# A change to a kernel

A Trainium2 kernel in Tile for eight cores. Each change is traced through the code before it is run; then its result is given, and at the end why.

## The inputs

From the reference program:

~~~python
kernel_name = 'mk_macaron_d1_jaxref_r4_713f3a'
~~~

The reference program's inputs, by name, type and shape, before any split over the cores:

~~~text
L0_attn_x: bfloat16 [8, 512, 256]
L0_attn_Wqkv: bfloat16 [4, 768, 256]
L0_attn_bqkv: bfloat16 [4, 768]
L0_attn_Wo: bfloat16 [4, 256, 256]
L0_attn_bo: bfloat16 [4, 256]
L0_ffn_Wc: bfloat16 [256, 32, 4]
L0_ffn_bc: bfloat16 [32, 4]
L0_ffn_W1: bfloat16 [32, 4, 256, 32]
L0_ffn_b1: bfloat16 [32, 4, 32]
L0_ffn_W2: bfloat16 [32, 4, 256, 32]
L0_ffn_b2: bfloat16 [32, 4, 256]
~~~

## The kernel

This version passes the check below. Lines that stand in the diff are not repeated here, as marked.

~~~python
from concourse import mybir
from concourse.masks import make_identity
from concourse.libnrt import PhysicalAddress, logical_to_physical_core_id
from concourse.replica_groups import get_dma_mask_from_physical
CH = ("core_a", "core_b", "hbm")
BF = mybir.dt.bfloat16
F32 = mybir.dt.float32
ALU = mybir.AluOpType
ACTF = mybir.ActivationFunctionType
AX = mybir.AxisListType
ENG = mybir.EngineType
def input_shard_spec():
    return {
        "L0_attn_x": (CH, None, None),
        "L0_ffn_W1": (CH, None, None, None),
        "L0_ffn_W2": (CH, None, None, None),
        "L0_attn_Wqkv": (("core_a", "core_b"), "hbm", None),
        "L0_attn_Wo": (("core_a", "core_b"), "hbm", None),
    }
def kernel(tc, ins, outs):
    nc = tc.nc
    x = ins["L0_attn_x"]
    out = outs[0]
    with (
        tc.sbuf_pool(name="per", bufs=1) as per,
        tc.sbuf_pool(name="wk", bufs=2) as wk,
        tc.psum_pool(name="ps", bufs=1) as ps,
    ):
        turn = {"A": 0, "B": 0}
        ring = {"A": ("S", "T"), "B": ("Q", "C", "K", "C")}
        nbuf = {"S": 2, "T": 2, "C": 2, "Q": 1, "K": 1}
        def bank(tag, dt=F32, shape=None):
            shape = shape or ([128, 512] if dt == F32 else [128, 1024])
            if tag in turn:
                r = ring[tag]
                t = r[turn[tag] % len(r)]
                turn[tag] += 1
# ... lines 38 to 43 stand in the diff
        nc.scalar.dma_start(out=xb[:], in_=x[0].rearrange("(k p) d -> p k d", p=128))
        wc = per.tile([128, 2, 128], BF, name="wc")
        nc.sync.dma_start(out=wc[:], in_=ins["L0_ffn_Wc"][:, :, :].rearrange("(h p) e s -> p h (e s)", p=128))
        w2s = per.tile([128, 16, 64], BF, name="w2s")
        nc.sync.dma_start(out=w2s[:], in_=ins["L0_ffn_W2"][:, :, :, :].rearrange("e s (p h) f -> p (e s) (h f)", h=2))
        tieL = per.tile([3, 128], BF, name="tieL")
# ... lines 50 to 59 stand in the diff
        ident = per.tile([128, 128], BF, name="ident")
        warm = per.tile([1, 1], F32, name="warm")
        nc.vector.memset(warm[:], 0.0)
        nc.scalar.activation(warm[:], warm[:], ACTF.Exp)
        mhalf = per.tile([128, 1], F32, name="mhalf")
        nc.vector.memset(mhalf[:], -0.5)
        pmat = per.tile([128, 4, 128], BF, name="pmat")
        nc.vector.memset(pmat[:], 0.0)
        tieF = per.tile([3, 32], F32, name="tieF")
        tieV = per.tile([3, 32], F32, name="tieV")
        tieH = per.tile([3, 32], BF, name="tieH")
        tieR = per.tile([3, 32], BF, name="tieR")
        masks = per.tile([128, 2], F32, name="masks")
        auxm = per.tile([128, 2], F32, name="auxm")
# ... lines 74 to 80 stand in the diff
        x1 = per.tile([128, 4, 256], F32, name="x1")
        x2 = per.tile([128, 4, 256], F32, name="x2")
        xaT = per.tile([128, 2, 4, 128], BF, name="xaT")
# ... lines 84 to 139 stand in the diff
                    for h in range(2):
                        nc.tensor.transpose(pt[:, (e * 2 + h) * 128:(e * 2 + h + 1) * 128],
                                            w2r[:, e, h].rearrange("p s f -> p (s f)"), ident[:])
                nc.scalar.copy(w2m[:].rearrange("q e (p h) -> q e h p", h=2),
                               pt[:].rearrange("q (e h p) -> q e h p", e=4, h=2))
                incs.append(send(1, W2, w2m[:].rearrange("p a b -> p (a b)")))
                wam = per.tile([128, 4, 2, 128], BF, name="wam")
                pt = bank("A", BF)
                for c in range(4):
# ... lines 149 to 211 stand in the diff
                        nc.tensor.matmul(gb[k][j][:, h, :], xn[32 * j:32 * j + 32, k, h::2],
                                         perm[32 * j:32 * j + 32, k, :], start=True, stop=True)
# ... lines 214 to 257 stand in the diff
                        nc.tensor.matmul(rb[:, e8 * 64:(e8 + 1) * 64], W2v[:, e, 128 * h:128 * h + 128],
# ... lines 259 to 269 stand in the diff
                    for j in range(4):
                        nc.tensor.transpose(tb[:, (h * 4 + j) * 128:(h * 4 + j + 1) * 128], rpT[h][:, 4 * k + j, :], ident[:])
                rp[k] = wk.tile([128, 2, 4, 128], BF, name="rp", tag="rp", bufs=4)
# ... lines 273 to 312 stand in the diff
                    nc.tensor.matmul(o, WAv[:, R_, c, h, :], xaT[:, h, i, :], start=(h == 0), stop=(h == 1))
            qkb[i] = (qb, kb)
        def kq_out(i):
            qb, kb = qkb[i]
            q0 = wk.tile([128, 2, 2, 128], BF, name="q0", tag="q0", bufs=3)
            kx = wk.tile([128, 2, 2, 128], BF, name="kx", tag="kx", bufs=4)
            for u in range(2):
                nc.scalar.activation(kx[:, u].rearrange("p b t -> p (b t)"), kb[:, 0:256], ACTF.Identity,
                                     bias=auxm[:, u:u + 1], scale=masks[:, u:u + 1])
                nc.vector.scalar_tensor_tensor(q0[:, u], qb[:], masks[:, u:u + 1],
                                               bqm[:, u, :, i:i + 1].to_broadcast([128, 2, 128]), ALU.mult, ALU.add)
# ... lines 324 to 346 stand in the diff
                nc.vector.tensor_reduce(mpads[i][:, :, 32 * r + 16:32 * r + 16 + 129:128].rearrange("p u b -> p b u"),
                                        s1[i, w][r2][:].rearrange("p (b u k) -> p b u k", b=2, u=2), AX.X, ALU.max, negate=True)
        def shift(i):
            mts[i] = bank("C", BF, [128, 512])
            for u in range(2):
                for b in range(2):
                    nc.tensor.transpose(mts[i][:, (u * 2 + b) * 128:(u * 2 + b + 1) * 128],
                                        mpads[i][:, u, 16 * u + b * 128:16 * u + b * 128 + 128], ident[:])
        def shift_out(i):
# ... lines 356 to 370 stand in the diff
                    for u in range(2):
                        sl = (b * 2 + u) * 128
                        hd = 8 * b + 2 * r + u
                        nc.tensor.matmul(obs[i][:, hd, :], pTs[i, r][:, sl:sl + 128], vps[i][:, hd, :], start=True, stop=True)
        def weigh_out(i):
            ob = obs[i]
            rc = wk.tile([128, 16], F32, name="rc", tag="rc")
            nc.vector.reciprocal(rc[:], ob[:, :, 16])
            o = wk.tile([128, 16, 16], BF, name="o", tag="o")
            nc.vector.tensor_tensor(o[:], ob[:, :, 0:16], rc[:].unsqueeze(2).to_broadcast([128, 16, 16]), ALU.mult)
            os_[i] = o
        def turn_o(i):
            ot = bank("C", BF, [128, 256])
            for h in range(2):
                nc.tensor.transpose(ot[:, h * 128:(h + 1) * 128], os_[i][:, 8 * h:8 * h + 8, :].rearrange("p a b -> p (a b)"), ident[:])
            oT = wk.tile([128, 2, 128], BF, name="oT", tag="oT")
            nc.scalar.copy(oT[:].rearrange("p h m -> p (h m)"), ot[:])
            oTs[i] = oT
        def project(i):
            ybs[i] = bank("C", shape=[128, 256])
            for h in range(2):
                nc.tensor.matmul(ybs[i][:].rearrange("p (c e) -> p c e", c=2), oTs[i][:, h, :], WAv[:, 2 * i:2 * i + 2, 3, h, :],
                                 start=(h == 0), stop=(h == 1))
        def project_out(i):
            nc.scalar.copy(Y[:, i, :], ybs[i][:])
# ... lines 396 to 427 stand in the diff
                nc.tensor.matmul(ub[k][:], pmat[r, i, :], Y[r, i, :], start=False, stop=(i == 3))
        def residual(k):
# ... lines 430 to 436 stand in the diff
                    rank = arm.logical % 8
                    phys = [logical_to_physical_core_id(arm.logical - rank + r, arm.node_id_4) for r in range(8)]
                    mask = [get_dma_mask_from_physical(p, phys[0]) for p in phys]
                    if rank:
                        pa = PhysicalAddress.from_phys(phys[0])
                        cc.remote_dma(ys[j][:, rank, :], ym[j][:], remote_sem=cc.sems[j], pid=pa.pnc, routing_id=pa.rid,
                                      dma_engine_mask=mask[rank])
                    else:
                        cc.wait_inc(cc.sems[j], sum(m.bit_count() for m in mask[1:]), acquire=[ys[j][:]])
            with tc.If(pid == 0):
# ... lines 447 to 449 stand in the diff
~~~

## The check

Each version is built for the chip and then run in the instruction-level simulator with its race detector on. The run must end, and the outputs must be finite and agree with the reference within bounds. A version can fail by a data race, a semaphore race, a deadlock, NaN or inf, wrong values, a read of memory that it has not written, or a refusal by the build. The simulator fills memory that was never written with NaN and refuses most reads of bytes that still belong to an earlier tile. Tile gives a tile its slot at its first write; tiles of one tag take their slots in the order in which the code first writes them, while other ready work may be reordered; a deadlock over slots is found when the kernel is built.

## Change 1, to the kernel above

~~~diff
--- before.py
+++ after.py
@@ -38,6 +38,8 @@
                 tag = t
             return ps.tile(shape, dt, name="bk" + tag, tag=tag, bufs=nbuf[tag])
         pid = nc.sync.partition_id()
+        order = tc.manual_schedule(engines={ENG.PE, ENG.DVE, ENG.Activation, ENG.Pool})
+        order.__enter__()
         w1s = per.tile([128, 16, 64], BF, name="w1s")
         nc.sync.dma_start(out=w1s[:], in_=ins["L0_ffn_W1"][:, :, :, :].rearrange("e s (p h) f -> p (e s) (h f)", h=2))
         xb = per.tile([128, 4, 256], BF, name="xb")
@@ -50,10 +52,16 @@
         nc.vector.memset(tieL[:], 1.0)
         nc.sync.dma_start(out=tieL[0:1, :], in_=ins["L0_ffn_bc"][:, :].rearrange("e s -> (e s)").unsqueeze(0))
         was = per.tile([128, 4, 256], BF, name="was")
+        nc.sync.dma_start(out=was[:, 0:3, :], in_=ins["L0_attn_Wqkv"][0].rearrange("(c p) d -> p c d", p=128))
+        nc.scalar.dma_start(out=was[:, 3, :], in_=ins["L0_attn_Wo"][0])
         b1 = per.tile([32, 128], BF, name="b1")
+        nc.sync.dma_start(out=b1[:], in_=ins["L0_ffn_b1"][:, :, :].rearrange("e s f -> e (s f)"))
         b2 = per.tile([128, 256], BF, name="b2")
+        nc.sync.dma_start(out=b2[:], in_=ins["L0_ffn_b2"][:, :, :].rearrange("e s d -> (e s) d"))
         bqkv = per.tile([4, 768], BF, name="bqkv")
+        nc.scalar.dma_start(out=bqkv[:], in_=ins["L0_attn_bqkv"][:, :])
         bo = per.tile([128, 256], BF, name="bo")
+        nc.scalar.dma_start(out=bo[:], in_=ins["L0_attn_bo"][:, :].unsqueeze(0).to_broadcast([32, 4, 256]))
         W1 = per.tile([128, 8, 1024], BF, name="W1")
         W2 = per.tile([128, 8, 1024], BF, name="W2")
         WA = per.tile([128, 8, 1024], BF, name="WA")
@@ -74,7 +82,8 @@
         ablk = per.tile([128, 32, 4, 16], BF, name="ablk")
         dmask = per.tile([128, 64], BF, name="dmask")
         sel = per.tile([128, 32, 4], BF, name="sel")
-        onesel = per.tile([4, 4, 128], BF, name="onesel")
+        bvD = per.tile([128, 2, 4, 128], BF, name="bvD")
+        bop = per.tile([128, 256], BF, name="bop")
         bqm = per.tile([128, 2, 2, 4], F32, name="bqm")
         mpads = [per.tile([128, 2, 272], BF, name=f"mpad{j}") for j in range(4)]
         vps = [per.tile([128, 16, 17], BF, name=f"vp{j}") for j in range(4)]
@@ -84,56 +93,75 @@
         Y = per.tile([128, 4, 256], BF, name="Y")
         ym = [per.tile([128, 256], BF, name=f"ym{j}") for j in range(4)]
         ys = [per.tile([128, 8, 256], BF, name=f"ys{j}") for j in range(4)]
-        def layernorm(src, xn, k, on_act=False):
+        lns = {}
+        def ln_stats(src, k):
             st = wk.tile([128, 6], F32, name="st", tag="st", bufs=4)
             nc.vector.bn_stats(st[:], src[:, k, :])
-            mv = wk.tile([128, 2], F32, name="mv", tag="mv", bufs=4)
+            mv = wk.tile([128, 2], F32, name="mv", tag="mv", bufs=5)
             nc.vector.bn_aggr(mv[:], st[:])
             ve = wk.tile([128, 1], F32, name="ve", tag="ve", bufs=4)
             nc.vector.tensor_scalar(ve[:], mv[:, 1:2], 1e-5, None, ALU.add)
-            rs = wk.tile([128, 1], F32, name="rs", tag="rs", bufs=4)
+            rs = wk.tile([128, 1], F32, name="rs", tag="rs", bufs=5)
             nc.gpsimd.tensor_tensor(rs[:], ve[:], mhalf[:], ALU.pow)
-            if on_act:
-                nb = wk.tile([128, 1], F32, name="nb", tag="nb", bufs=4)
-                nc.vector.scalar_tensor_tensor(nb[:], mv[:, 0:1], -1.0, rs[:], ALU.mult, ALU.mult)
-                nc.scalar.activation(xn[:, k, :], src[:, k, :], ACTF.Identity, bias=nb[:], scale=rs[:])
-            else:
-                nc.vector.tensor_scalar(xn[:, k, :], src[:, k, :], mv[:, 0:1], rs[:], ALU.subtract, ALU.mult)
+            lns[k] = (mv, rs)
+        def ln_dve(src, xn, k):
+            mv, rs = lns[k]
+            nc.vector.tensor_scalar(xn[:, k, :], src[:, k, :], mv[:, 0:1], rs[:], ALU.subtract, ALU.mult)
+        def ln_act(src, xn, k):
+            mv, rs = lns[k]
+            nb = wk.tile([128, 1], F32, name="nb", tag="nb", bufs=4)
+            nc.vector.scalar_tensor_tensor(nb[:], mv[:, 0:1], -1.0, rs[:], ALU.mult, ALU.mult)
+            nc.scalar.activation(xn[:, k, :], src[:, k, :], ACTF.Identity, bias=nb[:], scale=rs[:])
         def transposed(xn, k):
             pt = bank("B", BF, [128, 2, 128])
             for h in range(2):
                 nc.tensor.transpose(pt[:, h, :], xn[:, k, h * 128:(h + 1) * 128], ident[:])
             return pt
         xn1 = wk.tile([128, 4, 256], BF, name="xn", tag="xn")
-        with tc.manual_schedule(engines={ENG.Pool}):
-            make_identity(nc, ident[:])
-            nc.gpsimd.iota(tieF[:], pattern=[[1, 32]], base=0, channel_multiplier=0, allow_small_or_imprecise_dtypes=True)
-            for k in range(4):
-                v = pmat[32 * k:32 * k + 32]
-                nc.gpsimd.affine_select(out=v, in_=v, compare_op=ALU.not_equal, fill=1.0, base=0,
-                                        pattern=[[-1, 4], [1, 128]], channel_multiplier=-4)
-            w1m = per.tile([128, 4, 2, 4, 32], BF, name="w1m")
-            nc.vector.tensor_copy(w1m[:].rearrange("p e h s f -> p e s h f"),
-                                  w1s[:].rearrange("p (e s) (h f) -> p e s h f", s=4, h=2))
+        make_identity(nc, ident[:])
+        nc.gpsimd.iota(tieF[:], pattern=[[1, 32]], base=0, channel_multiplier=0, allow_small_or_imprecise_dtypes=True)
+        for k in range(4):
+            v = pmat[32 * k:32 * k + 32]
+            nc.gpsimd.affine_select(out=v, in_=v, compare_op=ALU.not_equal, fill=1.0, base=0,
+                                    pattern=[[-1, 4], [1, 128]], channel_multiplier=-4)
+        nc.vector.memset(dmask[:], 0.0)
+        for s in range(4):
+            nc.vector.memset(dmask[32 * s:32 * s + 32, 16 * s:16 * s + 16], 1.0)
+        nc.vector.tensor_scalar(tieV[:], tieF[:], 1e-6 / 31.0, None, ALU.mult)
+        nc.vector.tensor_copy(tieH[:], tieV[:])
+        nc.vector.tensor_sub(tieR[:], tieV[:], tieH[:])
+        nc.vector.tensor_copy(tieR[0:2, :], tieH[0:2, :])
+        nc.vector.memset(tieR[0:1, :], 1.0)
+        idv = ident[:].rearrange("p (r q c) -> p q r c", r=4, q=2)
+        for q in range(2):
+            nc.vector.tensor_reduce(masks[:, q:q + 1], idv[:, q], AX.XY, ALU.add)
+            nc.vector.tensor_reduce(auxm[:, q:q + 1], idv[:, 1 - q, :, 0:1], AX.XY, ALU.add)
+        for k in range(4):
+            s = slice(32 * k, 32 * k + 32)
+            nc.vector.tensor_copy(sel[s], ident[s, 32 * k:32 * k + 4].unsqueeze(1).to_broadcast([32, 32, 4]))
+        nc.vector.memset(ablk[:], 0.0)
+        w1m = per.tile([128, 4, 2, 4, 32], BF, name="w1m")
+        nc.vector.tensor_copy(w1m[:].rearrange("p e h s f -> p e s h f"),
+                              w1s[:].rearrange("p (e s) (h f) -> p e s h f", s=4, h=2))
+        W1v = W1[:].rearrange("p r (e h q) -> p (r e) h q", e=4, h=2)
+        W2v = W2[:].rearrange("p r (e d) -> p (r e) d", e=4)
+        WAv = WA[:].rearrange("p r (c h q) -> p r c h q", c=4, h=2)
+        def startup_tail():
             with tc.collective(replica_groups=[list(range(8))], shared_outs=[W1[:], W2[:], WA[:]], sems=3) as cc:
                 def send(j, dst, src):
                     return cc.remote_dma_broadcast_einops(dst[:], src, remote_sem=cc.sems[j], repeat="R p f -> S p R f")
                 incs = [send(0, W1, w1m[:].rearrange("p a b c d -> p (a b c d)"))]
-                late = [(was[:, 0:3, :], ins["L0_attn_Wqkv"][0].rearrange("(c p) d -> p c d", p=128), was[0:1, 0, 0:1]),
-                        (was[:, 3, :], ins["L0_attn_Wo"][0], was[0:1, 3, 0:1]),
-                        (b1[:], ins["L0_ffn_b1"][:, :, :].rearrange("e s f -> e (s f)"), b1[0:1, 0:1]),
-                        (b2[:], ins["L0_ffn_b2"][:, :, :].rearrange("e s d -> (e s) d"), b2[0:1, 0:1]),
-                        (bqkv[:], ins["L0_attn_bqkv"][:, :], bqkv[0:1, 0:1]),
-                        (bo[:], ins["L0_attn_bo"][:, :].unsqueeze(0).to_broadcast([32, 4, 256]), bo[0:1, 0:1])]
-                for d, i, t in late:
-                    nc.vector.tensor_copy(t, w1m[0:1, 0, 0, 0, 0:1])
-                for d, i, t in late:
-                    nc.sync.dma_start(out=d, in_=i)
-                for k in range(4):
-                    layernorm(xb, xn1, k)
+                ln_stats(xb, 0)
+                ln_stats(xb, 1)
+                ln_dve(xb, xn1, 0)
+                ln_stats(xb, 2)
+                ln_dve(xb, xn1, 1)
+                ln_stats(xb, 3)
+                ln_dve(xb, xn1, 2)
                 w2r = per.tile([128, 4, 2, 4, 32], BF, name="w2r")
                 nc.vector.tensor_copy(w2r[:].rearrange("p e h s f -> p e s h f"),
                                       w2s[:].rearrange("p (e s) (h f) -> p e s h f", s=4, h=2))
+                ln_dve(xb, xn1, 3)
                 w2m = per.tile([128, 4, 256], BF, name="w2m")
                 pt = bank("A", BF)
                 for e in range(4):
@@ -149,63 +177,49 @@
                     for h in range(2):
                         nc.tensor.transpose(pt[:, (c * 2 + h) * 128:(c * 2 + h + 1) * 128],
                                             was[:, c, h * 128:(h + 1) * 128], ident[:])
-                nc.scalar.copy(wam[:].rearrange("q c h p -> q (c h p)"), pt[:])
+                nc.vector.tensor_copy(wam[:].rearrange("q c h p -> q (c h p)"), pt[:])
+                nc.gpsimd.memset(bvD[:], 0.0)
                 incs.append(send(2, WA, wam[:].rearrange("p a b c -> p (a b c)")))
                 for d, inc, sem in zip((W1, W2, WA), incs, cc.sems):
                     cc.wait_inc(sem, inc, acquire=[d[:]])
             for j in range(4):
                 nc.gpsimd.memset(mpads[j][:], 0.0)
                 nc.gpsimd.memset(vps[j][:], 1.0)
-        W1v = W1[:].rearrange("p r (e h q) -> p (r e) h q", e=4, h=2)
-        W2v = W2[:].rearrange("p r (e d) -> p (r e) d", e=4)
-        WAv = WA[:].rearrange("p r (c h q) -> p r c h q", c=4, h=2)
-        nc.vector.tensor_scalar(tieV[:], tieF[:], 1e-6 / 31.0, None, ALU.mult)
-        nc.vector.tensor_copy(tieH[:], tieV[:])
-        nc.vector.tensor_sub(tieR[:], tieV[:], tieH[:])
-        nc.vector.tensor_copy(tieR[0:2, :], tieH[0:2, :])
-        nc.vector.memset(tieR[0:1, :], 1.0)
-        nc.vector.memset(dmask[:], 0.0)
-        for s in range(4):
-            nc.vector.memset(dmask[32 * s:32 * s + 32, 16 * s:16 * s + 16], 1.0)
-        nc.vector.memset(ablk[:], 0.0)
-        idv = ident[:].rearrange("p (r q c) -> p q r c", r=4, q=2)
-        for q in range(2):
-            nc.vector.tensor_reduce(masks[:, q:q + 1], idv[:, q], AX.XY, ALU.add)
-            nc.vector.tensor_reduce(auxm[:, q:q + 1], idv[:, 1 - q, :, 0:1], AX.XY, ALU.add)
-        for k in range(4):
-            s = slice(32 * k, 32 * k + 32)
-            nc.vector.tensor_copy(sel[s], ident[s, 32 * k:32 * k + 4].unsqueeze(1).to_broadcast([32, 32, 4]))
-        nc.vector.tensor_copy(onesel[:], ident[0:4, 0:4].unsqueeze(2).to_broadcast([4, 4, 128]))
-        def ffn(src, dst, xn=None, pre=None, post=None):
-            normed = xn is not None
-            if not normed:
-                xn = wk.tile([128, 4, 256], BF, name="xn", tag="xn")
+            pb = bank("A", BF, [128, 4, 4])
+            for j, g in enumerate((0, 1, 4, 5)):
+                nc.tensor.transpose(pb[:, j, :], bqkv[0:4, g * 128:(g + 1) * 128], ident[0:4, 0:4])
+            for u in range(2):
+                nc.vector.tensor_scalar(bqm[:, u], pb[:, 0:2, :], masks[:, u:u + 1], None, ALU.mult)
+            for i in range(4):
+                nc.vector.tensor_copy(bvD[:, :, i, i::32], pb[:, 2:4, i:i + 1].to_broadcast([128, 2, 4]))
+        startup_tail()
+        def ffn(src, dst, xn, pre=None, post=None):
+            normed = pre is None
             permT = wk.tile([128, 512], BF, name="permT", tag="permT")
             perm = wk.tile([128, 4, 128], BF, name="perm", tag="perm")
             G = wk.tile([128, 2, 128, 16], BF, name="G", tag="G", bufs=1)
-            wb, gb = {}, {}
-            def route(k):
-                if not normed:
-                    pre(k)
-                    layernorm(src, xn, k)
+            wb, gb, xnT, ib = {}, {}, {}, {}
+            def turn(k):
                 wb[k] = bank("B")
                 pt = wb[k][:, 0:128].bitcast(BF)
                 for h in range(2):
                     nc.tensor.transpose(pt[:, h * 128:(h + 1) * 128], xn[:, k, h * 128:(h + 1) * 128], ident[:])
-                xnT = wk.tile([128, 2, 128], BF, name="xnT", tag="xnT", bufs=4)
-                nc.scalar.copy(xnT[:].rearrange("p h t -> p (h t)"), pt)
+                xnT[k] = wk.tile([128, 2, 128], BF, name="xnT", tag="xnT", bufs=4)
+                nc.scalar.copy(xnT[k][:].rearrange("p h t -> p (h t)"), pt)
+            def logits(k):
                 lg = wb[k][:, 128:256].rearrange("p (n t) -> p n t", t=32)
                 nc.tensor.matmul(lg, tieL[:], tieR[:].unsqueeze(1).to_broadcast([3, 4, 32]), start=True, stop=False)
                 for h in range(2):
-                    nc.tensor.matmul(lg, wc[:, h, :], xnT[:, h, :], start=False, stop=(h == 1))
+                    nc.tensor.matmul(lg, wc[:, h, :], xnT[k][:, h, :], start=False, stop=(h == 1))
                 mx = wk.tile([128, 4], F32, name="mx", tag="mx", bufs=4)
                 nc.vector.tensor_reduce(mx[:], lg, AX.X, ALU.max)
                 nc.vector.tensor_tensor(permT[:, 128 * k:128 * k + 128].rearrange("p (n t) -> p n t", t=32), lg,
                                         mx[:].unsqueeze(2).to_broadcast([128, 4, 32]), ALU.is_equal)
-            def gather(k):
+            def choose(k):
                 pp = wb[k][:, 256:320].bitcast(BF)
                 nc.tensor.transpose(pp, permT[:, k * 128:(k + 1) * 128], ident[:])
                 nc.scalar.copy(perm[:, k, :], pp)
+            def gather(k):
                 gb[k] = [bank("A", shape=[128, 2, 128]) for _ in range(4)]
                 for h in range(2):
                     for j in range(4):
@@ -214,44 +228,72 @@
             def spread(k):
                 for j in range(4):
                     o = G[:, :, :, 4 * k + j]
-                    if (normed and j % 2) or (not normed and (k < 3 or j % 2)):
+                    if j % 2:
                         nc.scalar.copy(o, gb[k][j][:])
                     else:
                         nc.vector.tensor_copy(o, gb[k][j][:])
-            route(0)
-            route(1)
+            def bias(eb):
+                ib[eb] = bank("B")
+                nc.tensor.matmul(ib[eb][:], b1[:], ident[0:32, 8 * eb:8 * eb + 8].unsqueeze(2).to_broadcast([32, 8, 64]),
+                                 start=True, stop=False)
+            def pre_a(k):
+                if not normed:
+                    pre(k)
+                    ln_stats(src, k)
+            def pre_b(k):
+                if not normed:
+                    ln_act(src, xn, k)
+            pre_a(0)
+            pre_a(1)
+            pre_b(0)
+            turn(0)
+            pre_a(2)
+            pre_b(1)
+            turn(1)
+            pre_a(3)
+            logits(0)
+            pre_b(2)
+            turn(2)
+            choose(0)
+            logits(1)
+            pre_b(3)
+            turn(3)
             gather(0)
-            route(2)
+            choose(1)
+            bias(0)
+            logits(2)
             spread(0)
             gather(1)
-            route(3)
+            choose(2)
+            bias(1)
+            logits(3)
             spread(1)
             gather(2)
+            choose(3)
+            bias(2)
             spread(2)
             gather(3)
+            bias(3)
             spread(3)
             for eb in range(4):
-                ib = bank("B")
-                nc.tensor.matmul(ib[:], b1[:], ident[0:32, 8 * eb:8 * eb + 8].unsqueeze(2).to_broadcast([32, 8, 64]),
-                                 start=True, stop=False)
                 for e8 in range(8):
                     e = eb * 8 + e8
                     for h in range(2):
-                        nc.tensor.matmul(ib[:, e8 * 64:(e8 + 1) * 64], W1v[:, e, h, :],
+                        nc.tensor.matmul(ib[eb][:, e8 * 64:(e8 + 1) * 64], W1v[:, e, h, :],
                                          G[:, h, 4 * e:4 * e + 4, :].rearrange("p s n -> p (s n)"),
                                          start=False, stop=(h == 1 and e8 == 7))
                 if eb % 2:
-                    iv = ib[:].rearrange("p (e s n) -> p e s n", e=8, s=4)
+                    iv = ib[eb][:].rearrange("p (e s n) -> p e s n", e=8, s=4)
                     for s in range(4):
                         nc.scalar.activation(ablk[32 * s:32 * s + 32, eb * 8:eb * 8 + 8, s, :],
                                              iv[32 * s:32 * s + 32, :, s, :], ACTF.Relu)
                 else:
                     nc.vector.scalar_tensor_tensor(ablk[:, eb * 8:eb * 8 + 8].rearrange("p e s n -> p e (s n)"),
-                                                   ib[:].rearrange("p (e q) -> p e q", e=8), 0.0,
+                                                   ib[eb][:].rearrange("p (e q) -> p e q", e=8), 0.0,
                                                    dmask[:].unsqueeze(1).to_broadcast([128, 8, 64]), ALU.max, ALU.mult)
             rpT = [wk.tile([128, 16, 128], BF, name=f"rpT{h}", tag=f"rpT{h}", bufs=1) for h in range(2)]
-            for h in range(2):
-                for eb in range(4):
+            for eb in range(4):
+                for h in range(2):
                     rb = bank("A" if h == 0 else "B")
                     for e8 in range(8):
                         e = eb * 8 + e8
@@ -259,11 +301,11 @@
                                          ablk[:, e].rearrange("p s n -> p (s n)"), start=True, stop=True)
                     o = rpT[h][:, :, eb * 32:eb * 32 + 32].rearrange("p n e -> p e n")
                     i = rb[:].rearrange("p (e n) -> p e n", n=16)
-                    if eb % 2 or (h == 1 and eb == 2):
+                    if h:
                         nc.scalar.copy(o, i)
                     else:
                         nc.vector.tensor_copy(o, i)
-            rp = {}
+            rp, sb = {}, {}
             def back(k):
                 tb = bank("A", BF)
                 for h in range(2):
@@ -273,40 +315,58 @@
                 cp = nc.scalar.copy if k % 2 else nc.vector.tensor_copy
                 cp(rp[k][:].rearrange("p h j d -> p (h j d)"), tb[:])
             def scatter(k):
-                sb = bank("B", shape=[128, 256])
-                nc.tensor.matmul(sb[:], permT[:, 128 * k:128 * k + 128], b2[:], start=True, stop=False)
+                sb[k] = bank("B", shape=[128, 256])
+                nc.tensor.matmul(sb[k][:], permT[:, 128 * k:128 * k + 128], b2[:], start=True, stop=False)
                 for h in range(2):
                     for j in range(4):
                         n = 4 * k + j
-                        nc.tensor.matmul(sb[32 * j:32 * j + 32, 128 * h:128 * h + 128], permT[:, 32 * n:32 * n + 32],
+                        nc.tensor.matmul(sb[k][32 * j:32 * j + 32, 128 * h:128 * h + 128], permT[:, 32 * n:32 * n + 32],
                                          rp[k][:, h, j, :], start=False, stop=(h == 1))
-                nc.vector.scalar_tensor_tensor(dst(k), sb[:], 0.5, src[:, k, :], ALU.mult, ALU.add)
-            for t in range(6):
-                if t < 4:
-                    back(t)
-                if 0 <= t - 1 < 4:
-                    scatter(t - 1)
-                if t >= 2 and post:
-                    post(t - 2)
+            def add(k):
+                nc.vector.scalar_tensor_tensor(dst(k), sb[k][:], 0.5, src[:, k, :], ALU.mult, ALU.add)
+                if post:
+                    post(k, 0)
+            back(0)
+            back(1)
+            scatter(0)
+            back(2)
+            add(0)
+            scatter(1)
+            back(3)
+            add(1)
+            scatter(2)
+            add(2)
+            scatter(3)
+            add(3)
+            if post:
+                for k in range(4):
+                    post(k, 1)
         xna = wk.tile([128, 4, 256], BF, name="xn", tag="xn")
-        def before_attention(k):
-            layernorm(x1, xna, k, on_act=True)
+        def before_attention(k, part):
+            if part == 0:
+                ln_stats(x1, k)
+                if k:
+                    ln_act(x1, xna, k - 1)
+                if k == 3:
+                    ln_act(x1, xna, 3)
+                return
             pt = transposed(xna, k)
             for h in range(2):
                 o = xaT[:, h, :, 32 * k:32 * k + 32].rearrange("p i m -> p m i")
                 i = pt[:, h, :].rearrange("p (m i) -> p m i", i=4)
                 nc.scalar.copy(o, i)
         ffn(xb, lambda k: x1[:, k, :], xn1, post=before_attention)
-        pb = bank("A", BF, [128, 2, 4])
-        for g in range(2):
-            nc.tensor.transpose(pb[:, g, :], bqkv[0:4, g * 128:(g + 1) * 128], ident[0:4, 0:4])
-        for u in range(2):
-            nc.vector.tensor_scalar(bqm[:, u], pb[:], masks[:, u:u + 1], None, ALU.mult)
+        pbo = bank("A", shape=[128, 256])
+        for i in range(4):
+            for h in range(2):
+                nc.tensor.matmul(pbo[:].rearrange("p (c e) -> p c e", c=2), bvD[:, h, i, :], WAv[:, 2 * i:2 * i + 2, 3, h, :],
+                                 start=(i == 0 and h == 0), stop=(i == 3 and h == 1))
+        nc.vector.tensor_tensor(bop[:], pbo[:], bo[:], ALU.add)
         qkb, q0s, kxs, q2s, pTs, obs, s1, s2, mts, os_, oTs, ybs = ({} for _ in range(12))
         def kq(i):
             qb = bank("Q", shape=[128, 2, 128])
             kb = bank("K")
-            for g in (2, 3, 0, 1):
+            for g in range(4):
                 R_, c = 2 * i + g // 3, g % 3
                 for h in range(2):
                     o = qb[:, g, :] if g < 2 else kb[:, (g - 2) * 128:(g - 1) * 128]
@@ -324,23 +384,25 @@
             q0s[i], kxs[i] = q0, kx
         def val(i):
             vb = qkb[i][1][:, 256:512]
-            nc.tensor.matmul(vb, onesel[:, i, :], bqkv[:, 512:768], start=True, stop=False)
             for h in range(2):
                 nc.tensor.matmul(vb.rearrange("p (c e) -> p c e", c=2), xaT[:, h, i, :], WAv[:, 2 * i + 1, 1:3, h, :],
-                                 start=False, stop=(h == 1))
+                                 start=(h == 0), stop=(h == 1))
         def val_out(i):
             nc.scalar.copy(vps[i][:, :, 0:16], qkb[i][1][:, 256:512].rearrange("p (h e) -> p h e", e=16))
-        def scores(tag, w, lhs, rhs):
-            sb = [bank(tag) for _ in range(2)]
+        def scores(f, w, g, v):
+            jobs = []
+            if 0 <= f < 4:
+                s1[f, w] = [bank("S") for _ in range(2)]
+                jobs += [(s1[f, w][r], 2 * w + r, q0s[f], kxs[f]) for r in range(2)]
+            if 0 <= g < 4:
+                s2[g, v] = [bank("T") for _ in range(2)]
+                jobs += [(s2[g, v][r], 2 * v + r, kxs[g], q2s[g]) for r in range(2)]
             for b in range(2):
                 for u in range(2):
                     sl = (b * 2 + u) * 128
-                    for r in range(2):
-                        p = 32 * (2 * w + r)
-                        nc.tensor.matmul(sb[r][:, sl:sl + 128], lhs[p:p + 32, u, b, :], rhs[p:p + 32, u, b, :], start=True, stop=True)
-            return sb
-        def first(i, w):
-            s1[i, w] = scores("S", w, q0s[i], kxs[i])
+                    for sb, r, lhs, rhs in jobs:
+                        p = slice(32 * r, 32 * r + 32)
+                        nc.tensor.matmul(sb[:, sl:sl + 128], lhs[p, u, b, :], rhs[p, u, b, :], start=True, stop=True)
         def first_out(i, w):
             for r2 in range(2):
                 r = 2 * w + r2
@@ -356,15 +418,13 @@
             q2 = wk.tile([128, 2, 2, 128], BF, name="q2", tag="q2")
             nc.vector.tensor_tensor(q2[:].rearrange("p u b t -> p (u b t)"), mts[i][:], q0s[i][:].rearrange("p u b t -> p (u b t)"), ALU.add)
             q2s[i] = q2
-        def second(i, w):
-            s2[i, w] = scores("T", w, kxs[i], q2s[i])
         def second_out(i, w):
             for r2 in range(2):
                 pT = wk.tile([128, 512], BF, name="pT", tag="pT", bufs=6)
                 nc.scalar.activation(pT[:], s2[i, w][r2][:], ACTF.Exp, scale=0.25)
                 pTs[i, 2 * w + r2] = pT
         def weigh(i, w):
-            if w == 0:
+            if i not in obs:
                 obs[i] = bank("C", shape=[128, 16, 17])
             for r in (2 * w, 2 * w + 1):
                 for b in range(2):
@@ -396,32 +456,36 @@
         def at(f, i, *a):
             if 0 <= i < 4:
                 f(i, *a)
-        with tc.manual_schedule(engines={ENG.PE, ENG.DVE, ENG.Activation}):
-            for c in range(-2, 5):
-                at(kq, c + 2)
-                at(second_out, c, 0)
-                at(first_out, c + 1, 0)
-                at(kq_out, c + 2)
-                at(project_out, c - 1)
-                at(second, c, 1)
-                at(first, c + 1, 1)
-                at(weigh, c, 0)
-                at(first_out, c + 1, 1)
-                at(second_out, c, 1)
-                at(val, c + 2)
-                at(val_out, c + 2)
-                at(weigh, c, 1)
-                at(shift, c + 1)
-                at(weigh_out, c)
-                at(shift_out, c + 1)
-                at(first, c + 2, 0)
-                at(turn_o, c)
-                at(second, c + 1, 0)
-                at(project, c)
+        at(kq, 0)
+        at(kq_out, 0)
+        at(val, 0)
+        at(val_out, 0)
+        at(kq, 1)
+        for c in range(-2, 4):
+            scores(c + 2, 0, c, 1)
+            at(first_out, c + 2, 0)
+            at(second_out, c, 1)
+            at(kq_out, c + 3)
+            at(project, c - 1)
+            at(project_out, c - 1)
+            scores(c + 2, 1, c, 0)
+            at(first_out, c + 2, 1)
+            at(second_out, c, 0)
+            at(val, c + 3)
+            at(val_out, c + 3)
+            at(weigh, c, 1)
+            at(weigh, c, 0)
+            at(kq, c + 4)
+            at(shift, c + 2)
+            at(shift_out, c + 2)
+            at(weigh_out, c)
+            at(turn_o, c)
+        project(3)
+        project_out(3)
         ub = [bank("A", shape=[128, 256]) for _ in range(4)]
         for k in range(4):
             r = slice(32 * k, 32 * k + 32)
-            nc.tensor.matmul(ub[k][:], sel[r].rearrange("p a b -> p (a b)"), bo[r], start=True, stop=False)
+            nc.tensor.matmul(ub[k][:], sel[r].rearrange("p a b -> p (a b)"), bop[r], start=True, stop=False)
         for i in range(4):
             for k in range(4):
                 r = slice(32 * k, 32 * k + 32)
@@ -430,7 +494,8 @@
             nc.vector.scalar_tensor_tensor(x2[:, k, :], ub[k][:], 0.25, x1[:, k, :], ALU.mult, ALU.add)
         ov = out[:, :, :].rearrange("r (k p) d -> p r k d", p=128)
         with tc.collective(replica_groups=[list(range(8))], shared_outs=[t[:] for t in ys], sems=4) as cc:
-            ffn(x2, lambda k: ym[k][:], pre=residual)
+            xn2 = wk.tile([128, 4, 256], BF, name="xn", tag="xn")
+            ffn(x2, lambda k: ym[k][:], xn2, pre=residual)
             cc.wait_entry_barrier(synchronizes=[t[:] for t in ys])
             for j in range(4):
                 for arm in tc.SwitchCoreId([ENG.Pool], n=128):
@@ -447,3 +512,4 @@
                 for j in range(4):
                     nc.sync.dma_start(out=ov[:, 0, j, :], in_=ym[j][:])
                     nc.sync.dma_start(out=ov[:, 1:8, j, :], in_=ys[j][:, 1:8, :])
+        order.__exit__(None, None, None)
~~~

### Trace

**Step 1. The hunks in order.**
- One `tc.manual_schedule` over PE, DVE, Activation and Pool is entered after `pid` and exited on the last line. The two smaller ones go.
- `was`, `b1`, `b2`, `bqkv`, `bo` are loaded early on the sync and scalar queues. The token copies that delayed them go.
- `onesel` goes; `bvD` [128,2,4,128] and `bop` [128,256] come.
- `layernorm` splits into `ln_stats`, `ln_dve`, `ln_act`; `mv` and `rs` get 5 buffers.
- DVE setup moves before the sends. The `wam` copy moves to DVE. `pb` becomes [128,4,4] and fills `bqm` and `bvD`.
- `ffn` is reordered: `turn`, `logits`, `choose`, `gather`, `bias`, `spread`; the reload loop is eb-outer; `add` is split off.
- `pbo` folds the v bias into `bop`; `val` loses its bias matmul.
- `scores` serves two phases at once; the attention loop is rewritten; `xn2` is allocated by the caller.

**Step 2. What fixed order demands.** With four engines in program order, all their streams are projections of one serial order. A cycle then needs a tile whose first write precedes, in that serial order, the last access of the tile that holds its slot. So each tag is walked serially.

**Step 3. Startup.** Pool runs identity, iota, the `pmat` selects, send 0, the `pow` ops, send 1, the `bvD` memset, send 2, the waits, then the `mpads` and `vps` memsets. Do the selects wait on something late? They need `nc.vector.memset(pmat[:], 0.0)`, early on DVE. Does `ln_dve(xb, xn1, 0)` wait on a Pool op stuck behind send 0? Send 0 needs `w1m`, which DVE copies before `ln_stats`. Send 1 needs `w2m`: `w2r` on DVE, transposes, the scalar copy, all earlier in the text. Send 2 needs the DVE `wam` copy, just above. Pool's waits depend on peers' sends, and each core issues all three sends before waiting. No local cycle appears.

**Step 4. Early loads.** Does anything still write `was` or its companions after the DMA? The loop `nc.vector.tensor_copy(t, w1m...)` is deleted, so the DMA is the only writer, and Tile draws the semaphore to each reader. `bo` keeps the access pattern of the removed list.

**Step 5. Banks in the first `ffn`.** Ring A at entry: `w2m` S, `wam` T, `pb` S, so turn is 3. `gather(0)` takes T, S, T, S. Its second T needs `wam`'s bank, its second S needs `pb`'s; the copies out of both precede it.
- Ring B: `turn(0..3)` take Q, C, K, C.
- `bias(0)` takes Q; `wb[0]` is last read by `choose(0)`, which comes before `turn(3)`.
- `bias(1)` takes C from `wb[1]`; `choose(1)` has run. `logits(3)` writes the other C bank.
- `bias(2)` takes K after `choose(2)`; `bias(3)` takes C after `choose(3)`.
- `gather(1)` follows `spread(0)`, and so on through `gather(3)` after `spread(2)`.

Rings A and B are sufficient here.

**Step 6. Accumulation across the gap.** `bias(eb)` opens a group with `start=True`, and expert matmuls add much later. Can another start clear its bits? The Trainium skill's PSUM page says a first matmul clears its whole 2 KiB bank on the quadrants it writes. `ib[eb]` owns a whole bank until its Relu, and no other tile lives there, so the partial bias survives. In `wb[k]`, transpose, logits and `pp` follow each other as finished groups, and `pp` cannot precede the DVE read that makes `permT`.

**Step 7. Rest of `ffn`.** Ring B continues at 8: `rb` for h=1 takes Q, C, K, C after each `ib` was read. A has 19: T, S, T, S. `back` takes A 23 to 26, `scatter` B 12 to 15, `transposed` B 16 to 19. `scatter(0)` comes after `back(1)` and reads `rp[0]`, copied already. `rp` has four buffers for four tiles. `post(k,0)` runs `ln_act(k-1)` after `ln_stats(k)`; at most two or three `mv` live, against 5. `post(k,1)` reads `xna` after all four `ln_act`.

**Step 8. The bias folding.** `pb[:, j, r]` holds `bqkv[r, g*128+p]` for g = 0, 1, 4, 5, so j = 2, 3 are the two v halves. `bvD[:, :, i, i::32]` is [128,2,4] and so is its broadcast source; it sets columns i, i+32, i+64, i+96. Then `pbo` row 32k+i is bv_i times Wo_i, with `WAv[:, 2 * i:2 * i + 2, 3, h, :]` as in `project`. Is that where the consumer looks? `sel` gives output row 4m+c the row 32k+c of `bop`, and `pmat` has its one at m = 4p+i, so Y column block i reaches rows with remainder i. They agree. Softmax weights divide by the ones column of `vps`, so adding bv before or after weighting is equal up to rounding. The other columns of `bvD` are zero through the Pool memset, and `bop` adds one PSUM and one SBUF input, which is legal.

**Step 9. Attention by hand.** Before the loop: `kq(0)`, outputs, `val(0)`, `val_out(0)`, `kq(1)`; single-buffer K is released by `val_out(0)`.
- c=-2: S pair for (0,0), `first_out`, `kq_out(1)`, S pair for (0,1), `val(1)`, `val_out(1)`, `kq(2)`, `shift(0)` takes C.
- c=0: S pair (2,0) with T pair (0,1); `second_out(0,1)` precedes the T pair (0,0). `weigh(0,1)` takes C freed by `shift_out(0)`; `shift(2)` takes that of `mts[1]`; `turn_o(0)` takes that of `mts[2]`, freed by `shift_out(2)` before `weigh_out(0)`.
- c=1: `project(0)` takes `obs[0]`'s bank, `weigh` that of `turn_o(0)`, `shift(3)` that of `ybs[0]` after `project_out(0)`.
- c=3: only second-phase work; `project(3)` follows the loop.

`q2` (2): `q2s[2]` is written after the last scores of `q2s[0]`. `q0` (3): `q0s[3]` replaces `q0s[0]`, last read in `shift_out(0)`. `pT` (6): four live per round, freed by `weigh`.

**Step 10. Row tiles and `val`.** `scores` issues up to four row groups close together. Do two share a bank? Each job has its own tile, and r = 2w+0,1 against 2v+0,1 with v = 1-w gives four distinct row groups; the skill's PSUM warning about different row tiles in one bank is not met. `val` starts with `start=(h == 0)` in `kb`'s bank; that clears bits, not the finished k data.

**Step 11. Second `ffn` and end.** `ub` takes A 28 to 31; `pre_a(3)` frees the last before `gather(0)`. `xn2` takes `xn1`'s slot, last read in `gather(3)` of the first call. `pre=residual` makes `normed` false. The exit stands after the `If` block, inside the pools. How the builder treats `SwitchCoreId` under a manual order is not in the printed lines.

**Step 12. Weighing.** No slot, order, shape or bias fault was found. The riskiest new access is the `bias(1)` write into a C bank, closed by `choose(1)` standing before it. Remaining doubt lies in control flow under the manual order and in rounding of `bop`. The forecast is a pass.

Verdict before the run: it passes the check (chance of passing: 82 in 100).

### Result

The version passed the check.

## Why change 1 passed

A near version deadlocked:

~~~text
concourse.bass_interp.DeadlockException: Deadlock detected!
Tile bkK_763 (needed by I-764, InstMatmult from kernel.py::373) is waiting for a slot of tag 'K' of pool 'ps' (bufs=1); all of that tag's slots are held by bkK_747.
If the tiles on a line above must be live at the same time, raise bufs= for their tag or give some of them another tag.
Core 0, ins I-765, InstMatmult from kernel.py::373 deadlocked waiting for instruction I-764, InstMatmult from kernel.py::373 to start in instruction I-765
Core 0, ins I-766, InstMatmult from kernel.py::373 deadlocked waiting for instruction I-765, InstMatmult from kernel.py::373 to start in instruction I-766
[cut]
~~~

From that version to this one:

~~~diff
--- before.py
+++ after.py
@@ -367,5 +367,5 @@
             qb = bank("Q", shape=[128, 2, 128])
             kb = bank("K")
-            for g in (2, 3, 0, 1):
+            for g in range(4):
                 R_, c = 2 * i + g // 3, g % 3
                 for h in range(2):
@@ -459,4 +459,6 @@
         at(kq, 0)
         at(kq_out, 0)
+        at(val, 0)
+        at(val_out, 0)
         at(kq, 1)
         for c in range(-2, 4):
@@ -464,18 +466,15 @@
             at(first_out, c + 2, 0)
             at(second_out, c, 1)
-            if c == -2:
-                at(val, 0)
-                at(val_out, 0)
             at(kq_out, c + 3)
             at(project, c - 1)
             at(project_out, c - 1)
             scores(c + 2, 1, c, 0)
-            at(kq, c + 4)
             at(first_out, c + 2, 1)
             at(second_out, c, 0)
-            at(weigh, c, 1)
             at(val, c + 3)
             at(val_out, c + 3)
+            at(weigh, c, 1)
             at(weigh, c, 0)
+            at(kq, c + 4)
             at(shift, c + 2)
             at(shift_out, c + 2)
~~~

The tightest place is tag `K`: `nbuf` gives it one buffer, and `kb` carries k for `kq_out` and also the target that `val` writes and `val_out` reads. With PE in code order, the next `kq` must stand after the previous `val`, and it waits for the slot until `val_out` has read `kb`. Here `at(val, 0)` and `at(val_out, 0)` stand before `at(kq, 1)`, and inside the loop `at(val_out, c + 3)` stands before `at(kq, c + 4)`.

The near version put `val(0)` under `if c == -2:`, after `at(kq, 1)`. The message says bkK_763, needed by I-764, waits while bkK_747 holds the only slot. If tiles and instructions share one counter, `kq(0)` with its eight matmuls, `kq_out(0)` with two tiles and four operations, and the next `qb` fill 748 to 762. That fits `kq(1)` against `kq(0)`, the pair that the code order gives by itself: the slot is free only after `val_out(0)`, and the `val(0)` that it reads from queues behind I-764 on PE.

The same version had `kq(c + 4)` before `val(c + 3)`, so `kq(2)` would have met `val(1)` in the same way; not run. The kernel before the change ran `val_out(c + 2)` before the next round's `kq`. The rule follows from the code's fixed order and the one-slot tag, and the message confirms it.

On a chip. No chip run of this version is shown, and a pass in the simulator leaves that open.

The trace in hindsight. The forecast was right. Step 9 decided it: "single-buffer K is released by `val_out(0)`", then its c=-2 list puts `val_out(1)` before `kq(2)`. It did not spell out the K handover for c=-1, where `val_out(2)` precedes `kq(3)`.

Step 3 is false at "Pool's waits depend on peers' sends": `cc.wait_inc` by default executes nothing and holds no engine; later accesses to W1, W2 and WA on this core wait. Its conclusion of no local cycle stands.

The bank turns recount correctly: A enters the first `ffn` at 3, and `ub` takes 28 to 31. The pass settles the doubts about `SwitchCoreId` under the manual order, which step 11 left to unseen builder behaviour, and about rounding of `bop`.

To carry over. When a change fixes engine order and moves work between pipeline rounds, list for each one-buffer tag the last access of each tile, and check that it stands before the next tile's first write; here `val` and `val_out` are the late users of `kb`.
